# A change to a kernel

A Trainium2 kernel in Tile for eight cores. Each change is traced through the code before it is run; then its result is given, and at the end why.

## The inputs

From the reference program:

~~~python
kernel_name = 'mk_adaln_ffn_d1_seqx_r4_7fd389'
~~~

The reference program's inputs, by name, type and shape, before any split over the cores:

~~~text
x: bfloat16 [16, 256, 512]
cond_2048: bfloat16 [16, 512]
L0_cond_Wq: bfloat16 [256, 256]
L0_cond_Wk: bfloat16 [256, 256]
L0_cond_Wv: bfloat16 [256, 256]
L0_cond_b: bfloat16 [1]
L0_ffn_w_gate_up: bfloat16 [4096, 512]
L0_ffn_w_proj: bfloat16 [512, 2048]
~~~

## The kernel

This version passes the check below.

~~~python
import concourse.tile as tile
import concourse.bass as bass
from concourse import mybir
from concourse.masks import make_identity
BF = mybir.dt.bfloat16
F32 = mybir.dt.float32
I32 = mybir.dt.int32
U16 = mybir.dt.uint16
AF = mybir.ActivationFunctionType
ALU = mybir.AluOpType
AX = mybir.AxisListType
GROUP = [list(range(8))]
EPS = 1.1920928955078125e-07
SAFE = 300.0
def input_shard_spec():
    c = ("core_a", "core_b", "hbm")
    return {
        "x": (c, None, None),
        "cond_2048": (c, None),
        "L0_ffn_w_gate_up": (c, None),
        "L0_ffn_w_proj": (None, c),
    }
def kernel(tc, ins, outs):
    nc = tc.nc
    out = outs[0]
    x, cond = ins["x"], ins["cond_2048"]
    with tc.sbuf_pool(name="cs", bufs=1) as cs, \
         tc.sbuf_pool(name="wk", bufs=2) as wk, \
         tc.psum_pool(name="ps3", bufs=1) as ps3, \
         tc.psum_pool(name="ps1", bufs=2) as ps1, \
         tc.psum_pool(name="psV", bufs=1) as psV, \
         tc.psum_pool(name="psG", bufs=2) as psG, \
         tc.manual_schedule():
        wqkv = cs.tile([128, 3, 2, 256], BF, name="wqkv")
        xt = cs.tile([128, 4, 512], BF, name="xt")
        wg = cs.tile([128, 3072], BF, name="wg")
        mr = cs.tile([2, 512], BF, name="mr")
        xr = x[:, :, :].rearrange("b (k p) t -> p b k t", p=128)
        wsrc = ins["L0_ffn_w_gate_up"][:, :].rearrange("(a p) d -> p a d", p=128)
        wdst = wg[:, 0:2048].rearrange("p (a d) -> p a d", a=4)
        nc.scalar.dma_start(out=wqkv[:, 1, 0], in_=ins["L0_cond_Wk"][0:128, :])
        nc.scalar.dma_start(out=mr[:], in_=cond[:, :])
        nc.sync.dma_start(out=wqkv[:, 0, 0], in_=ins["L0_cond_Wq"][0:128, :])
        nc.sync.dma_start(out=xt[:, 0:2], in_=xr[:, 0])
        nc.sync.dma_start(out=wdst[:, 0:2], in_=wsrc[:, 0:2])
        for i, n in enumerate(("L0_cond_Wq", "L0_cond_Wk")):
            nc.sync.dma_start(out=wqkv[:, i, 1], in_=ins[n][128:256, :])
        nc.sync.dma_start(out=wqkv[:, 2], in_=ins["L0_cond_Wv"][:, :].rearrange("(a p) c -> p a c", p=128))
        nc.sync.dma_start(out=wdst[:, 2:4], in_=wsrc[:, 2:4])
        nc.sync.dma_start(out=xt[:, 2:4], in_=xr[:, 1])
        nc.sync.dma_start(out=wg[:, 2048:3072].rearrange("p (a d) -> p a d", a=4),
                          in_=ins["L0_ffn_w_proj"][:, :].rearrange("(a p) d -> p a d", p=128))
        warm = cs.tile([128, 512], BF, name="warm")
        nc.vector.memset(warm[:], 0.0)
        one = cs.tile([128, 1], F32, name="one")
        nc.vector.memset(one[:], 1.0)
        ones_bf = cs.tile([128, 1], BF, name="ones_bf")
        nc.vector.memset(ones_bf[:], 1.0)
        mhalf = cs.tile([128, 1], F32, name="mhalf")
        nc.vector.memset(mhalf[:], -0.5)
        tdum = cs.tile([128, 1], F32, name="tdum")
        nc.scalar.activation(tdum[:], one[:], AF.Exp)
        ident = cs.tile([128, 128], BF, name="ident")
        make_identity(nc, ident[:])
        pidx = cs.tile([128, 1], I32, name="pidx")
        nc.gpsimd.iota(pidx[:], pattern=[[0, 1]], base=0, channel_multiplier=1)
        jidx = cs.tile([128, 128], I32, name="jidx")
        nc.gpsimd.iota(jidx[:], pattern=[[1, 128]], base=0, channel_multiplier=0)
        ph = cs.tile([128, 1], I32, name="ph")
        nc.vector.tensor_scalar(ph[:], pidx[:], 4, None, op0=ALU.arith_shift_right)
        par = cs.tile([128, 1], I32, name="par")
        nc.vector.tensor_scalar(par[:], ph[:], 1, None, op0=ALU.bitwise_and)
        jh = cs.tile([128, 128], I32, name="jh")
        nc.vector.tensor_scalar(jh[:], jidx[:], 4, None, op0=ALU.arith_shift_right)
        phf = cs.tile([128, 1], F32, name="phf")
        nc.vector.tensor_copy(phf[:], ph[:])
        eo = cs.tile([128, 2], F32, name="eo")
        nc.vector.tensor_scalar(eo[:, 0:1], par[:], 0, None, op0=ALU.is_equal)
        nc.vector.tensor_scalar(eo[:, 1:2], par[:], 1, None, op0=ALU.is_equal)
        bdiag = cs.tile([128, 128], F32, name="bdiag")
        nc.vector.tensor_scalar(bdiag[:], jh[:], phf[:, 0:1], None, op0=ALU.is_equal)
        b64 = cs.tile([128, 128], BF, name="b64")
        nc.vector.memset(b64[:], 0.0)
        nc.vector.memset(b64[0:64, 0:64], 1.0)
        nc.vector.memset(b64[64:128, 64:128], 1.0)
        ones2 = cs.tile([2, 128], BF, name="ones2")
        nc.vector.memset(ones2[:], 1.0)
        ones_sq = cs.tile([128, 128], BF, name="ones_sq")
        nc.gpsimd.memset(ones_sq[:], 1.0)
        gall = cs.tile([128, 4], F32, name="gall")
        qmx = cs.tile([128, 4], F32, name="qmx")
        kmx = cs.tile([128, 4], F32, name="kmx")
        idf2 = cs.tile([2, 2], F32, name="idf2")
        nc.vector.tensor_copy(idf2[:], ident[0:2, 0:2])
        wps = ps3.tile([128, 3, 512], F32, name="wps", tag="t3")
        for _ in range(7):
            nc.tensor.matmul(wps[:, 0], warm[:, 0:128], warm[:], start=True, stop=True)
        def warm_pe(n, pool, tag):
            d = pool.tile([128, 512], F32, name="warmps", tag=tag)
            for _ in range(n):
                nc.tensor.matmul(d[:], warm[:, 0:128], warm[:], start=True, stop=True)
        wT = cs.tile([128, 3, 2, 256], BF, name="wT")
        def wtrans(parts, pool, tag, copy):
            tp = pool.tile([128, len(parts), 2, 128], BF, name="tp", tag=tag)
            for n, (i, ob) in enumerate(parts):
                for cb in range(2):
                    nc.tensor.transpose(tp[:, n, cb], wqkv[:, i, ob, cb * 128:(cb + 1) * 128], ident[:])
            (i, ob), (j, ob2) = parts[0], parts[-1]
            if i == j:
                dst = wT[:, i].rearrange("p c (o f) -> p o c f", o=2)[:, ob:ob2 + 1]
            else:
                dst = wT[:, i:j + 1, :, ob * 128:(ob + 1) * 128]
            if copy is nc.scalar:
                nc.scalar.copy(dst, tp[:])
            else:
                copy.tensor_copy(dst, tp[:])
        mcol = cs.tile([128, 10], F32, name="mcol")
        eff = cs.tile([2, 512], BF, name="eff")
        gd = cs.tile([2, 2], BF, name="gd")
        ge = cs.tile([128, 2, 2], F32, name="ge")
        def mask_a():
            a0 = cs.tile([2, 512], F32, name="a0")
            mm = cs.tile([2, 1], F32, name="mm")
            am = cs.tile([2, 1], F32, name="am")
            gv = cs.tile([2, 1], F32, name="gv")
            nc.vector.tensor_reduce(out=mm[:], in_=mr[:], op=ALU.max, axis=AX.X)
            nc.vector.tensor_scalar(am[:], mm[:], -1.0, 1.0, op0=ALU.mult, op1=ALU.add)
            nc.vector.tensor_scalar(gv[:], am[:], 0.0, None, op0=ALU.is_equal)
            nc.vector.tensor_scalar(gd[:], ident[0:2, 0:2], gv[:, 0:1], None, op0=ALU.mult)
            nc.vector.tensor_scalar(a0[:], mr[:], -1.0, 1.0, op0=ALU.mult, op1=ALU.add)
            nc.vector.tensor_scalar(eff[:], a0[:], am[:, 0:1], None, op0=ALU.is_equal)
        qs, ks, vs, yT = {}, {}, {}, {}
        BV = dict(pool=psV, tag="v")
        BG = dict(pool=psG, tag="g")
        qst = {}
        def qk_mm(c, i, pool=psG, tag="g"):
            b, ob = divmod(c, 2)
            osl = slice(ob * 128, ob * 128 + 128)
            qp = pool.tile([128, 512], F32, name="qk"[i] + "p", tag=tag)
            for cb in range(2):
                nc.tensor.matmul(qp[:], wT[:, i, cb, osl], xt[:, 2 * b + cb], start=cb == 0, stop=cb == 1)
            return qp
        def rmax(out, in_):
            nc.vector.tensor_reduce(out=out, in_=in_, op=ALU.max, axis=AX.X, apply_absolute_value=True)
        def gq(c):
            return mcol[:, 8 + c // 2:9 + c // 2]
        def q_part(c, bank):
            qp = qk_mm(c, 0, **bank)
            qs[c] = cs.tile([128, 512], BF, name=f"qt{c}")
            if c > 2:
                nc.scalar.copy(qs[c][:], qp[:])
            else:
                nc.vector.tensor_copy(qs[c][:], qp[:])
        kps, krs = {}, {}
        def k_mm(c, bank):
            kps[c] = qk_mm(c, 1, **bank)
        def k_evac(c):
            kp = kps[c]
            ke = cs.tile([128, 2, 512], BF, name=f"ke{c}")
            kr = cs.tile([128, 512], BF, name=f"kr{c}")
            if c > 2:
                nc.scalar.activation(kr[:], kp[:], AF.Copy, scale=gq(c))
            else:
                nc.vector.tensor_scalar(kr[:], kp[:], gq(c), None, op0=ALU.mult)
            for p in range(2):
                nc.gpsimd.tensor_scalar(ke[:, p], kr[:], eo[:, p:p + 1], None, op0=ALU.mult)
            ks[c], krs[c] = ke, kr
        def k_part(c, bank):
            k_mm(c, bank)
            k_evac(c)
        def q_max(c):
            rmax(qmx[:, c:c + 1], qs[c][:])
        def k_max(c):
            rmax(kmx[:, c:c + 1], krs[c][:] if c else ks[c][:].rearrange("p a t -> p (a t)"))
        def qkv_first():
            mps = psV.tile([128, 8], F32, name="mps", tag="v")
            qp = qk_mm(0, 0)
            gps = ps1.tile([128, 2], F32, name="gps", tag="t1")
            nc.tensor.matmul(gps[:], ones2[:], gd[:], start=True, stop=True)
            kp = qk_mm(0, 1)
            for kb in range(4):
                nc.tensor.matmul(mps[:, 2 * kb:2 * kb + 2], eff[:, kb * 128:(kb + 1) * 128], ident[0:2, 0:2],
                                 start=True, stop=True)
            qt = cs.tile([128, 512], BF, name="qt0")
            ke = cs.tile([128, 2, 512], BF, name="ke0")
            qs[0], ks[0] = qt, ke
            nc.scalar.copy(qt[:], qp[:])
            nc.vector.tensor_tensor(ge[:], eo[:].unsqueeze(1).broadcast_to([128, 2, 2]),
                                    gps[:].unsqueeze(2).broadcast_to([128, 2, 2]), op=ALU.mult)
            for p, lo, hi in ((0, 0, 128), (0, 128, 512), (1, 0, 512)):
                nc.vector.tensor_scalar(ke[:, p, lo:hi], kp[:, lo:hi], ge[:, 0, p:p + 1], None, op0=ALU.mult)
                if lo == 0 and p == 0:
                    nc.scalar.copy(mcol[:, 0:8], mps[:])
                    nc.scalar.copy(mcol[:, 8:10], gps[:])
        fl = cs.tile([128, 16], F32, name="fl")
        fl_all = cs.tile([128, 8, 16], F32, name="fl_all")
        unsafe = cs.tile([128, 1], I32, name="unsafe")
        okc = cs.tile([128, 1], BF, name="okc")
        qk = cs.tile([128, 4], F32, name="qk")
        def flag_qk():
            nc.vector.tensor_mul(qk[:], qmx[:], kmx[:])
        def flag_rows():
            bp = psV.tile([128, 4], F32, name="bp", tag="v")
            nc.tensor.matmul(bp[:], bdiag[:], qk[:], start=True, stop=True)
            nc.vector.tensor_scalar(gall[:], bp[:], SAFE, None, op0=ALU.is_le)
            oks = cs.tile([128, 1], F32, name="oks")
            nc.vector.tensor_reduce(out=oks[:], in_=gall[:], op=ALU.add, axis=AX.X)
            nc.vector.tensor_copy(okc[:], oks[:])
        def flag():
            n = psV.tile([128, 1], F32, name="nsafe", tag="v")
            nc.tensor.matmul(n[:], ones_sq[:], okc[:], start=True, stop=True)
            nc.vector.tensor_scalar(fl[:], n[:].broadcast_to([128, 16]), 511.5, None, op0=ALU.is_lt)
            with tc.collective(replica_groups=GROUP, shared_outs=[fl_all[:]], sems=1) as cc:
                inc = cc.remote_dma_broadcast_einops(fl_all[:], fl[:], remote_sem=cc.sems[0],
                                                     repeat="R p f -> S p R f")
                cc.wait_inc(cc.sems[0], inc, acquire=[fl_all[:]])
        def flag_any():
            nc.vector.tensor_reduce(out=unsafe[:], in_=fl_all[:, :, 0], op=ALU.max, axis=AX.X)
        def vproj(b, h, pool=psG, tag="g"):
            if h == 0:
                va = cs.tile([128, 4, 16, 17], BF, name=f"va{b}")
                vs[b] = va
                nc.gpsimd.tensor_copy(va[:, :, :, 16],
                                      mcol[:, b:8:2].unsqueeze(2).broadcast_to([128, 4, 16]))
            va = vs[b]
            vp = pool.tile([128, 2, 16, 16], F32, name="vp", tag=tag)
            for j in range(2):
                tb = 2 * h + j
                for cb in range(2):
                    nc.tensor.matmul(vp[:, j].rearrange("p a d -> p (a d)"),
                                     xt[:, 2 * b + cb, tb * 128:(tb + 1) * 128], wT[:, 2, cb],
                                     start=cb == 0, stop=cb == 1)
            nc.vector.tensor_tensor(va[:, 2 * h:2 * h + 2, :, 0:16], vp[:],
                                    mcol[:, 4 * h + b:4 * h + b + 3:2].unsqueeze(2).unsqueeze(3)
                                    .broadcast_to([128, 2, 16, 16]), op=ALU.mult)
        sc, pt = {}, {}
        def scores(k):
            c, pr, kb = k // 8, (k % 8) // 4, k % 4
            t3 = ps3.tile([128, 3, 512], F32, name="t3")
            t1 = ps1.tile([128, 512], F32, name="t1")
            for i in range(4):
                r = 32 * i
                nc.tensor.matmul(t3[:, i] if i < 3 else t1[:], ks[c][r:r + 32, pr, kb * 128:(kb + 1) * 128],
                                 qs[c][r:r + 32], start=True, stop=True)
            sc[k] = (t3, t1)
        def exp_a(k):
            p = wk.tile([128, 4, 512], BF, name="p", bufs=9)
            nc.scalar.activation(p[:, 0:3], sc[k][0][:], AF.Exp, scale=0.25)
            pt[k] = p
        def exp_b(k):
            nc.scalar.activation(pt[k][:, 3], sc[k][1][:], AF.Exp, scale=0.25)
        pvt = {}
        def pv_head(c, pr, i):
            b, ob = divmod(c, 2)
            if i == 0:
                pvt[c, pr] = psV.tile([128, 4, 4, 17], F32, name="pv", tag="v")
            pv = pvt[c, pr]
            k0 = 8 * c + 4 * pr
            for qb in range(4):
                for kb in range(4):
                    nc.tensor.matmul(pv[:, qb, i], pt[k0 + kb][:, i, qb * 128:(qb + 1) * 128],
                                     vs[b][:, kb, 8 * ob + 2 * i + pr], start=kb == 0, stop=kb == 3)
            if i == 3:
                if pr == 0:
                    yT[c] = cs.tile([128, 4, 2, 64], BF, name=f"y{c}")
                y = yT[c]
                rc = wk.tile([128, 4, 4], F32, name="rc")
                nc.vector.reciprocal(rc[:], pv[:, :, :, 16])
                nc.vector.tensor_tensor(y[:, :, pr].rearrange("p q (h d) -> p q h d", d=16),
                                        pv[:, :, :, 0:16], rc[:].unsqueeze(3).broadcast_to([128, 4, 4, 16]),
                                        op=ALU.mult)
        def exact_attention(c):
            b, ob = divmod(c, 2)
            kp = qk_mm(c, 1, **BV)
            mx = wk.tile([128, 4, 512], BF, name="mx", tag="p", bufs=9)
            kx, qh, px, pxt = (mx[:, n] for n in range(4))
            nc.vector.tensor_scalar(kx, kp[:], gq(c), None, op0=ALU.mult)
            bias = wk.tile([2, 512], BF, name="bias", bufs=1)
            nc.vector.tensor_scalar(bias[:], eff[:], -1.0, 1e30, op0=ALU.add, op1=ALU.mult)
            sel = wk.tile([2, 128], BF, name="sel", bufs=1)
            nc.vector.tensor_scalar(sel[:], ones2[:], idf2[:, b:b + 1], None, op0=ALU.mult)
            yf = yT[c][:].rearrange("p q e d -> p (q e d)")
            vf = vs[b][:].rearrange("p k h d -> p k (h d)")
            with tc.For_i(0, 32, 1) as it:
                h, qb = it // 4, it % 4
                nc.vector.tensor_scalar(qh, qs[c][:], bdiag[:, bass.ds(h * 16, 1)], None, op0=ALU.mult)
                sp = psV.tile([128, 512], F32, name="sx", tag="v")
                nc.tensor.matmul(sp[:], qh[:, bass.ds(qb * 128, 128)], kx, start=True, stop=False)
                nc.tensor.matmul(sp[:], sel[:], bias[:], start=False, stop=True)
                nm = wk.tile([128, 1], F32, name="nm", bufs=1)
                nc.vector.tensor_reduce(out=nm[:], in_=sp[:], op=ALU.max, axis=AX.X)
                nc.vector.tensor_scalar(nm[:], nm[:], -0.25, None, op0=ALU.mult)
                nc.scalar.activation(px, sp[:], AF.Exp, bias=nm[:, 0:1], scale=0.25)
                tp = psV.tile([128, 512], BF, name="pxt", tag="v")
                for kb in range(4):
                    nc.tensor.transpose(tp[:, kb * 128:(kb + 1) * 128], px[:, kb * 128:(kb + 1) * 128], ident[:])
                nc.vector.tensor_copy(pxt, tp[:])
                pv = psV.tile([128, 17], F32, name="pvx", tag="v")
                for kb in range(4):
                    nc.tensor.matmul(pv[:], pxt[:, kb * 128:(kb + 1) * 128],
                                     vf[:, kb, bass.ds(h * 17 + 136 * ob, 17)], start=kb == 0, stop=kb == 3)
                rc = wk.tile([128, 1], F32, name="rcx", bufs=1)
                nc.vector.reciprocal(rc[:], pv[:, 16:17])
                nc.vector.tensor_scalar(yf[:, bass.ds(qb * 128 + (h % 2) * 64 + (h // 2) * 16, 16)], pv[:, 0:16],
                                        rc[:, 0:1], None, op0=ALU.mult)
        def exact_ffn(c):
            yc = yT[c][:].rearrange("p q e (i d) -> p q i e d", d=16)
            with tc.For_i(0, 8, 1) as t:
                for n in range(2):
                    wf = WA[n][:].rearrange("p r f -> p (r f)")
                    gu = psV.tile([128, 2, 128], F32, name="gux", tag="v")
                    for i in range(2):
                        for kb in range(4):
                            o = (t // 2) * 1024 + (t % 2) * 128 + (4096 * i + 256 * kb)
                            nc.tensor.matmul(gu[:, i], wf[:, bass.ds(o, 128)], yc[:, kb], start=kb == 0, stop=kb == 3)
                    th = wk.tile([128, 256], BF, name="tanh", bufs=3)[:, 0:128]
                    nc.scalar.activation(th, gu[:, 0], AF.Tanh)
                    sl = wk.tile([128, 256], BF, name="sl", bufs=3)[:, 0:128]
                    nc.vector.scalar_tensor_tensor(sl, th, 1.0, gu[:, 0], op0=ALU.add, op1=ALU.mult)
                    hd = hT[c][:, bass.ds(8 * n + t, 1)].rearrange("p j f -> p (j f)")
                    h2 = h2T[c][:, bass.ds(8 * n + t, 1)].rearrange("p j f -> p (j f)")
                    nc.vector.tensor_tensor(hd, sl, gu[:, 1], op=ALU.mult)
                    nc.vector.tensor_tensor(h2, hd, hd, op=ALU.mult)
        WA = [cs.tile([128, 8, 1024], BF, name=f"WA{i}") for i in range(3)]
        wst = {}
        def w_load(i, evac, pool=psG, tag="g"):
            tp = pool.tile([128, 1024], BF, name="tpw", tag=tag)
            for j in range(8):
                if i < 2:
                    src = wg[:, (2 * i + j % 2) * 512 + (j // 2) * 128:][:, 0:128]
                else:
                    src = wg[:, 2048 + (j % 4) * 256 + (j // 4) * 128:][:, 0:128]
                nc.tensor.transpose(tp[:, j * 128:(j + 1) * 128], src, ident[:])
            raw = wk.tile([128, 1024], BF, name="wraw")
            ab = wk.tile([128, 1024], BF, name="wabs")
            wst[i] = [raw, ab]
            if evac == "act":
                nc.scalar.copy(raw[:], tp[:])
            else:
                nc.vector.tensor_copy(raw[:], tp[:])
                w_abs(i)
        def w_abs(i):
            raw, ab = wst[i]
            nc.vector.tensor_scalar(ab[:].bitcast(U16), raw[:].bitcast(U16), 0x7FFF, None, op0=ALU.bitwise_and)
        def w_scale(i, j, pool=psG, tag="g"):
            raw, ab = wst[i][0:2]
            if j == 0:
                wst[i].append(wk.tile([128, 1024], BF, name="whalf"))
            half = wst[i][2]
            sp = pool.tile([128, 512], F32, name="sp", tag=tag)
            nc.tensor.matmul(sp[:], b64[:], ab[:, j * 512:(j + 1) * 512], start=True, stop=True)
            nc.vector.tensor_scalar(half[:, j * 512:(j + 1) * 512], sp[:], 1.0 / 128.0, 0.5e-8,
                                    op0=ALU.mult, op1=ALU.max)
        def w_gt(i):
            raw, ab, half = wst[i]
            nc.vector.tensor_tensor(ab[:], ab[:], half[:], op=ALU.is_gt)
        def w_sign(i):
            raw, ab, half = wst[i]
            nc.vector.tensor_scalar(raw[:].bitcast(U16), raw[:].bitcast(U16), 0x8000, None, op0=ALU.bitwise_and)
            nc.vector.tensor_tensor(raw[:].bitcast(U16), raw[:].bitcast(U16), half[:].bitcast(U16),
                                    op=ALU.bitwise_or)
        def w_send(i, eng):
            raw, ab, half = wst[i]
            mine = cs.tile([128, 1024], BF, name=f"mine{i}")
            eng.tensor_tensor(mine[:], raw[:], ab[:], op=ALU.mult)
            with tc.collective(replica_groups=GROUP, shared_outs=[WA[i][:]], sems=1) as cc:
                inc = cc.remote_dma_broadcast_einops(WA[i][:], mine[:], remote_sem=cc.sems[0],
                                                     repeat="R p f -> S p R f")
                cc.wait_inc(cc.sems[0], inc, acquire=[WA[i][:]])
        hT, h2T, gut = {}, {}, {}
        HBS = ((0, 1, 4, 5), (8, 9, 12, 13), (2, 3, 6, 7), (10, 11, 14, 15))
        def gu_mm(hc, u, tail=False, bank=None):
            c, pr = divmod(hc, 2)
            if pr == 0 and u == 0 and c not in hT:
                hT[c] = wk.tile([128, 16, 128], BF, name="h")
                h2T[c] = wk.tile([128, 16, 128], BF, name="h2")
            if bank:
                gt = bank["pool"].tile([128, 512], F32, name="gux", tag=bank["tag"])
            elif tail and u % 2:
                gt = ps1.tile([128, 512], F32, name="gu1", tag="t1")
            else:
                gt = psG.tile([128, 512], F32, name="gu", tag="g")
            gu = gt[:].rearrange("p (a f) -> p a f", a=8)
            ysl = yT[c][:, :, pr]
            for i in range(8):
                hb = HBS[u][i % 4]
                r = hb // 4 + (4 if i >= 4 else 0)
                wv = WA[(hb % 4) // 2][:, r].rearrange("p (k f) -> p k f", k=4)
                for kb in range(4):
                    nc.tensor.matmul(gu[:, i], wv[:, kb, (hb % 2) * 128:(hb % 2) * 128 + 128], ysl[:, kb],
                                     start=kb == 0, stop=kb == 3)
            gut[hc, u] = gu
        def gu_act(hc, u, last=False):
            c, pr = divmod(hc, 2)
            gu = gut[hc, u]
            th = wk.tile([128, 256], BF, name="tanh", bufs=3)[:].rearrange("p (a f) -> p a f", a=4)
            nc.scalar.activation(th, gu[:, 0:4], AF.Tanh)
            sl = wk.tile([128, 256], BF, name="sl", bufs=3)[:].rearrange("p (a f) -> p a f", a=4)
            nc.vector.scalar_tensor_tensor(sl, th, 1.0, gu[:, 0:4], op0=ALU.add, op1=ALU.mult)
            hd = hT[c][:, 4 * u:4 * u + 4].rearrange("p j (i e d) -> p j i e d", e=2, d=16)[:, :, :, pr]
            h2d = h2T[c][:, 4 * u:4 * u + 4].rearrange("p j (i e d) -> p j i e d", e=2, d=16)[:, :, :, pr]
            nc.vector.tensor_tensor(hd, sl.rearrange("p j (i d) -> p j i d", d=16),
                                    gu[:, 4:8].rearrange("p j (i d) -> p j i d", d=16), op=ALU.mult)
            (nc.vector if last else nc.gpsimd).tensor_tensor(h2d, hd, hd, op=ALU.mult)
        ppt, invt, sst = {}, {}, {}
        def sumsq(c, lo=0, hi=16, tail=False):
            if lo == 0:
                sst[c] = (ps1 if tail else psV).tile([128, 1], F32, name="ss", tag="t1" if tail else "v")
            ss = sst[c]
            for hb in range(lo, hi):
                nc.tensor.matmul(ss[:], h2T[c][:, hb], ones_bf[:], start=hb == 0, stop=hb == 15)
            if hi == 16:
                v = wk.tile([128, 1], F32, name="v")
                nc.vector.tensor_scalar(v[:], ss[:], 0.25 / 2048.0, EPS / 16.0, op0=ALU.mult, op1=ALU.add)
                if c not in invt:
                    invt[c] = cs.tile([128, 1], F32, name=f"inv{c}")
                nc.gpsimd.tensor_tensor(invt[c][:], v[:], mhalf[:], op=ALU.pow)
        def proj(c, lo, hi, d0, d1, pool=None, tag="v"):
            if lo == 0:
                ppt[c, d0] = (pool or psV).tile([128, d1 - d0], F32, name="pp", tag=tag)[:]
            for j in range(lo, hi):
                hb = HBS[j // 4][j % 4]
                o = (hb % 2) * 512
                nc.tensor.matmul(ppt[c, d0], hT[c][:, j], WA[2][:, hb // 2, o + d0:o + d1],
                                 start=j == 0, stop=j == 15)
        ot, evt = {}, {}
        def scale_res(c, d0, d1):
            if c not in ot:
                ot[c] = cs.tile([128, 512], BF, name=f"o{c}")
            nc.vector.scalar_tensor_tensor(ot[c][:, d0:d1], ppt[c, d0], invt[c][:, 0:1], xt[:, c, d0:d1],
                                           op0=ALU.mult, op1=ALU.add)
        def projq(c, q):
            proj(c, 0, 16, q * 128, q * 128 + 128)
            scale_res(c, q * 128, q * 128 + 128)
        def store(c, d0, d1):
            b, ob = divmod(c, 2)
            dst = out[:, ob * 128:(ob + 1) * 128, d0:d1].rearrange("(r b) p t -> b p r t", b=2)
            nc.sync.dma_start(out=dst[b], in_=evt[c, d0][:])
        def bcast(cc, i, c, d0, d1):
            return cc.remote_dma_broadcast_einops(evt[c, d0][:], ot[c][:, d0:d1], remote_sem=cc.sems[i],
                                                  repeat="R p f -> S p R f")
        def new_every(c, d0=0, d1=512):
            if (c, d0) not in evt:
                evt[c, d0] = cs.tile([128, 8, d1 - d0], BF, name=f"every{c}_{d0}")
            return evt[c, d0][:]
        def send(c):
            with tc.collective(replica_groups=GROUP, shared_outs=[new_every(c)], sems=1) as cc:
                inc = bcast(cc, 0, c, 0, 512)
                cc.wait_inc(cc.sems[0], inc, acquire=[evt[c, 0][:]])
            store(c, 0, 512)
        mask_a()
        wtrans([(0, 0)], psG, "g", nc.scalar)
        wtrans([(1, 0)], psG, "g", nc.scalar)
        for _ in range(1):
            nc.tensor.matmul(wps[:, 1], warm[:, 0:128], warm[:], start=True, stop=True)
        qkv_first()
        scores(0)
        exp_a(0)
        w_load(0, "dve")
        wtrans([(2, 0), (2, 1)], psV, "v", nc.scalar)
        exp_b(0)
        fill = {k: [] for k in range(64)}
        post = {k: [] for k in range(64)}
        def at(k, fn, *a, **kw):
            fill[k].append((fn, a, kw))
        at(1, warm_pe, 2, **BV)
        at(2, warm_pe, 2, **BV)
        at(4, warm_pe, 2, **BG)
        at(0, w_scale, 0, 0)
        at(0, w_scale, 0, 1)
        at(0, vproj, 0, 0)
        at(0, vproj, 0, 1)
        at(0, w_gt, 0)
        at(0, w_sign, 0)
        at(0, w_send, 0, nc.vector)
        at(1, w_load, 1, "dve")
        at(2, wtrans, [(0, 1), (1, 1)], psV, "v", nc.vector)
        at(3, w_scale, 1, 0)
        at(3, w_scale, 1, 1)
        at(3, w_gt, 1)
        at(3, w_sign, 1)
        at(3, w_send, 1, nc.vector)
        at(4, q_part, 1, BG)
        at(4, k_mm, 1, BG)
        at(4, k_evac, 1)
        at(6, w_load, 2, "dve", **BV)
        at(7, w_scale, 2, 0, **BV)
        at(9, w_scale, 2, 1, **BV)
        at(9, w_gt, 2)
        at(10, q_part, 2, BV)
        at(10, w_sign, 2)
        at(10, w_send, 2, nc.gpsimd)
        at(11, k_part, 2, BV)
        at(13, vproj, 1, 0, **BV)
        at(15, vproj, 1, 1, **BV)
        at(14, q_part, 3, BV)
        at(19, k_part, 3, BV)
        at(22, flag_rows)
        at(23, flag)
        for c in range(2):
            at(8 * c + 17, sumsq, c)
        bg = {k: fill[k] for k in fill}
        fill = {k: [] for k in range(64)}
        for hc in range(8):
            c, pr = divmod(hc, 2)
            at(4 * hc + 4, pv_head, c, pr, 2)
            at(4 * hc + 4, pv_head, c, pr, 3)
        for k in range(40):
            fill[k].extend(bg[k])
        late = []
        for hc in range(8):
            for u in range(4):
                k = 4 * hc + 6 + u
                if k < 32:
                    at(k, gu_mm, hc, u)
                    post[k + 1].append((hc, u))
                else:
                    late.append((hc, u))
        for k, fn, c in ((9, q_max, 0), (10, q_max, 1), (12, k_max, 0), (13, k_max, 1), (14, q_max, 2), (15, k_max, 2),
                         (19, q_max, 3), (20, k_max, 3)):
            at(k, fn, c)
        at(20, flag_qk)
        for c in range(3):
            for q, k in enumerate((17, 18, 21, 22)):
                if c < 2:
                    at(8 * c + k, projq, c, q)
        def exact_all():
            with tc.If(nc.values_load(unsafe[0:1, 0:1], min_val=0, max_val=1) == 1):
                for d in (hT, h2T):
                    hx = wk.tile([128, 4, 512], BF, name="hx", tag="p", bufs=9)
                    for c in range(4):
                        d[c] = hx[:].rearrange("p a (b t) -> p (a b) t", b=4)
                for c in range(4):
                    exact_attention(c)
                    exact_ffn(c)
                    sumsq(c)
                    proj(c, 0, 16, 0, 512)
                    scale_res(c, 0, 512)
                    if c == 3:
                        evt[c, 0] = evt[0, 0]
                    send(c)
        at(23, send, 0)
        at(30, flag_any)
        at(31, send, 1)
        at(31, sumsq, 2)
        at(31, projq, 2, 0)
        for hc in range(8):
            c, pr = divmod(hc, 2)
            at(4 * hc + 3, pv_head, c, pr, 0)
            at(4 * hc + 3, pv_head, c, pr, 1)
        for k in range(32):
            if k:
                exp_a(k)
                for cu in post[k]:
                    gu_act(*cu)
                exp_b(k)
            if k < 31:
                scores(k + 1)
            for fn, a, kw in fill[k]:
                fn(*a, **kw)
        for cu in post[32]:
            gu_act(*cu)
        for fn, a, kw in fill[32]:
            fn(*a, **kw)
        parts = ((2, 0, 512), (3, 0, 256), (3, 256, 512))
        with tc.collective(replica_groups=GROUP, shared_outs=[new_every(*p) for p in parts], sems=3) as cc:
            for q in range(1, 4):
                pool, tag = ((psG, "g"), (ps1, "t1"), (psV, "v"))[q - 1]
                proj(2, 0, 16, q * 128, q * 128 + 128, pool, tag)
                scale_res(2, q * 128, q * 128 + 128)
            inc = bcast(cc, 0, *parts[0])
            cc.wait_inc(cc.sems[0], inc, acquire=[evt[2, 0][:]])
            store(*parts[0])
            prev = None
            for j, (hc, u) in enumerate(late):
                gu_mm(hc, u, tail=True)
                if prev:
                    gu_act(*prev)
                prev = (hc, u)
            gu_act(*prev, last=True)
            proj(3, 0, 12, 0, 256)
            sumsq(3, 0, 12, tail=True)
            sumsq(3, 12, 16, tail=True)
            proj(3, 12, 16, 0, 256)
            scale_res(3, 0, 256)
            inc = bcast(cc, 1, *parts[1])
            proj(3, 0, 16, 256, 512, pool=psG, tag="g")
            scale_res(3, 256, 512)
            inc2 = bcast(cc, 2, *parts[2])
            cc.wait_inc(cc.sems[1], inc, acquire=[evt[3, 0][:]])
            store(*parts[1])
            cc.wait_inc(cc.sems[2], inc2, acquire=[evt[3, 256][:]])
            store(*parts[2])
        exact_all()
~~~

## The check

Each version is built for the chip and then run in the instruction-level simulator with its race detector on. The run must end, and the outputs must be finite and agree with the reference within bounds. A version can fail by a data race, a semaphore race, a deadlock, NaN or inf, wrong values, a read of memory that it has not written, or a refusal by the build. The simulator fills memory that was never written with NaN and refuses most reads of bytes that still belong to an earlier tile. Tile gives a tile its slot at its first write; tiles of one tag take their slots in the order in which the code first writes them, while other ready work may be reordered; a deadlock over slots is found when the kernel is built.

## Change 1, to the kernel above

~~~diff
--- before.py
+++ after.py
@@ -497,8 +497,8 @@
         at(19, k_part, 3, BV)
         at(22, flag_rows)
         at(23, flag)
-        for c in range(2):
-            at(8 * c + 17, sumsq, c)
+        at(17, projq, 0, 0)
+        at(22, sumsq, 1)
         bg = {k: fill[k] for k in fill}
         fill = {k: [] for k in range(64)}
         for hc in range(8):
@@ -510,7 +510,7 @@
         late = []
         for hc in range(8):
             for u in range(4):
-                k = 4 * hc + 6 + u
+                k = 4 * hc + (6 if hc < 2 else 5) + u
                 if k < 32:
                     at(k, gu_mm, hc, u)
                     post[k + 1].append((hc, u))
@@ -519,11 +519,15 @@
         for k, fn, c in ((9, q_max, 0), (10, q_max, 1), (12, k_max, 0), (13, k_max, 1), (14, q_max, 2), (15, k_max, 2),
                          (19, q_max, 3), (20, k_max, 3)):
             at(k, fn, c)
+        at(16, sumsq, 0)
+        at(17, projq, 0, 1)
+        at(18, projq, 0, 2)
         at(20, flag_qk)
+        at(21, projq, 0, 3)
         for c in range(3):
-            for q, k in enumerate((17, 18, 21, 22)):
-                if c < 2:
-                    at(8 * c + k, projq, c, q)
+            for q, k in enumerate((14, 17, 18, 21)):
+                if c == 1:
+                    at(8 + k, projq, c, q)
         def exact_all():
             with tc.If(nc.values_load(unsafe[0:1, 0:1], min_val=0, max_val=1) == 1):
                 for d in (hT, h2T):
@@ -539,11 +543,11 @@
                     if c == 3:
                         evt[c, 0] = evt[0, 0]
                     send(c)
-        at(23, send, 0)
+        at(22, send, 0)
         at(30, flag_any)
-        at(31, send, 1)
-        at(31, sumsq, 2)
-        at(31, projq, 2, 0)
+        at(30, send, 1)
+        at(30, sumsq, 2)
+        at(30, projq, 2, 0)
         for hc in range(8):
             c, pr = divmod(hc, 2)
             at(4 * hc + 3, pv_head, c, pr, 0)
~~~

### Trace

1. The hunks in order.
 - Hunk 1: `at(8 * c + 17, sumsq, c)` for c = 0, 1 leaves `bg` (slots 17 and 25). `projq 0 0` enters `bg` at 17 and `sumsq 1` at 22. Touches psV tag "v", `h2T`, `invt`, `ot[0]`.
 - Hunk 2: gu_mm for hc ≥ 2 comes one slot earlier, at `4*hc+5+u`. Touches psG "g", `post`, `late`, wk "h"/"h2".
 - Hunk 3: `sumsq 0` goes to 16, `projq 0` q=1,2,3 to 17, 18, 21, and `projq 1` q=0..3 to 22, 25, 26, 29.
 - Hunk 4: `send 0` moves from 23 to 22; `send 1`, `sumsq 2` and `projq 2 0` move from 31 to 30. Touches the collectives, `every0_0`, `every1_0`.

2. Order inside a slot. The second `fill` gets the `pv_head` calls i=2,3 first (slot 4hc+4), then `fill[k].extend(bg[k])`, then gu_mm, the max calls, `sumsq 0` with the remaining projq of c=0 and 1 and `flag_qk`, then `send 0`, `flag_any`, `send 1`, `sumsq 2` and `projq 2 0`, and last `pv_head` i=0,1 (slot 4hc+3). In the main loop `exp_a(k)`, then `post[k]`, then `scores(k + 1)`, then `fill[k]` are emitted.

3. Is `yT` ready for the earlier gu_mm? `pv_head` i=3 of hc writes `y[:, :, pr]` in slot 4hc+4, and the new gu_mm starts at 4hc+5. For hc=2: y at 12, gu_mm at 13. For hc=7: y at 32, and its gu_mm slots are 33 to 36, so all four go to `late`, emitted after fill[32]. The producer comes first each time.

4. Run the slots. hc=0: 6..9. hc=1: 10..13. hc=2: 13..16. hc=3: 17..20. hc=4: 21..24. hc=5: 25..28. hc=6: 29, 30, 31, with u=3 at 32 failing `if k < 32`, hence late. `late` is (6,3), (7,0), (7,1), (7,2), (7,3). Slot 31 posts into `post[32]`, which `for cu in post[32]` drains. No unit is lost or doubled.

5. Slot 13 holds two gu_mm: (1,3) and (2,0). Do they exceed psG with bufs=2? `gu_act(1,2)` is in post[13], before fill[13], so its tile has its last reader already emitted. The two new tiles take both "g" slots. The remaining work of slot 13 is `vproj 1 0` on BV and `k_max 1`, neither asking for "g". post[14] reads (1,3) and (2,0) in that order, and only afterwards does fill[14] write gu(2,1). There is no wait on a later instruction. The `tanh` and `sl` tiles (bufs=3) are written and read within each `gu_act`, so two calls in a row fit.

6. Wk tags "h" and "h2" have two slots for `hT[0..3]`. `hT[2]` is created in fill[21] by gu_mm(4,0), but a slot is taken at first write, which is `gu_act(4,0)` in post[22]. Is `hT[0]` finished by then? Its readers are projq 0 at 17, 17, 18 and 21: `at(21, projq, 0, 3)` comes after gu_mm in fill[21], yet before post[22]. It closes by one slot. `h2T[0]` is read last by `sumsq 0` at 16.

7. The same for `hT[3]`: gu_mm(6,0) at 29, first write in post[30]. The readers of `hT[1]` are projq 1 at 8+14=22, 25, 26 and 29. The last is in fill[29], ahead of post[30]. `h2T[1]` ends at sumsq 1, slot 22. So neither reuse makes a cycle.

8. Are the sums taken over complete data?
 - sumsq 0 at 16: the last unit of c=0 is (1,3), acted at 14.
 - sumsq 1 at 22: the last unit is (3,3), gu_mm at 20, acted at 21.
 - sumsq 2 at 30: the last unit is (5,3), gu_mm at 28, acted at 29.
 
 The squares run on GpSimd and the matmul on TensorE; they are ordinary accesses to the tile `h2T`, so Tile tracks the dependency.

9. Does each `scale_res` have `invt` first? projq(0,0) is in bg[17], after sumsq 0 in 16. projq(1,0) is in slot 22 after bg[22], where `sumsq 1` stands. projq(2,0) follows sumsq 2 in slot 30. The `if c == 1` filter leaves c=0 to the explicit four calls, q=0 in bg and q=1..3 outside; all 512 columns of `ot[0]` are written.

10. psV has one slot, so could a tile be asked for while `pv` is open? `pv` is open from the end of slot 4hc+3 to the head of slot 4hc+4. In 15→16, 19→20, 23→24, 27→28 and 31→32 the last work of the first slot is `pv_head` i=0,1 and the first of the next is i=2,3. sumsq 0 at 16 follows the closing pair of hc=3. Slot 22 runs flag_rows, sumsq 1, projq(1,0), each a complete write and read. Slot 30 runs sumsq 2 and projq(2,0), finished before `pv_head` of hc=7 in 31. Every group of sumsq and projq has its bank to itself while it accumulates, and its first matmul carries `start` at hb==0 or j==0. The Trainium skill warns that a second first_mm in one bank would clear an open group's bits; here no second group opens in that bank.

11. WA[2] is read from slot 17 by projq; `w_send 2` is in slot 10 with `acquire=[WA[i][:]]`, unchanged. The reads of WA[0] by hc=2 from 13 and of WA[1] from 15 follow sends at 0 and 3.

12. `send 0` at 22 now precedes `flag` at 23. Is `ot[0]` complete? Its last quarter is in slot 21. `send 1` at 30 follows projq(1,3) at 29. Both write fresh `cs` buffers, `every0_0` and `every1_0`, with no earlier local access. Each collective before the tail has its own `sems=1` wait with its own `inc`, and the tail has `sems=3` with one wait for each of its three sends; the eight cores run the same program, so they keep one order: w_sends, send 0, flag, send 1, the tail, and then the sends of `exact_all` if its branch is taken. No core waits on something a peer emits after its own wait. How semaphores are assigned between collectives is not printed.

13. `flag_rows` at 22 reads `qk` from `flag_qk` at 20, unchanged. `flag_any` at 30 reads `fl_all` after the acquire in slot 23.

14. The tail. `late` has five units; `u % 2` sends (6,3) to ps1, (7,0) to psG, (7,1) to ps1, (7,2) to psG, (7,3) to ps1. Each is acted one step later, so at most two are live across the two pools. ps1 was last used by the scores t1 tiles, whose final reader is exp_b(31). `proj(2, ...)` for q=1..3 uses `invt[2]` from slot 30 and `hT[2]`, still held. `hT[3]` gets its (6,0..2) parts in 30..32 and the rest in the loop and the `gu_act(*prev, last=True)` after it, before `sumsq(3, ...)`.

15. Weighing. No fault came out of the trace. The riskiest new access is the first write of `hT[2]` in post[22] over the slot of `hT[0]`; `at(21, projq, 0, 3)` closes it by one slot. The doubled "g" use in slot 13 is next, closed by post[14]. The remaining doubt is the reordered collectives, whose internals are not printed. The forecast is that this version will pass.

Verdict before the run: it passes the check (chance of passing: 88 in 100).

### Result

The version passed the check.

## Why change 1 passed

A near version deadlocked:

~~~text
concourse.bass_interp.DeadlockException: Deadlock detected!
Tile h_1654 (needed by I-1713, InstTensorTensor from kernel.py::402) is waiting for a slot of tag 'h' (without tag= or offset=, a tile's tag is its name) of pool 'wk' (bufs=2); all of that tag's slots are held by h_1042, h_494.
Tile ss_1728 (needed by I-1729, InstMatmult from kernel.py::411) is waiting for a slot of tag 'v' of pool 'psV' (bufs=1); all of that tag's slots are held by bp_1722.
If the tiles on a line above must be live at the same time, raise bufs= for their tag or give some of them another tag.
[cut]
~~~

From that version to this one:

~~~diff
--- before.py
+++ after.py
@@ -498,6 +498,6 @@
         at(22, flag_rows)
         at(23, flag)
-        for c in range(2):
-            at((17, 22)[c], sumsq, c)
+        at(17, projq, 0, 0)
+        at(22, sumsq, 1)
         bg = {k: fill[k] for k in fill}
         fill = {k: [] for k in range(64)}
@@ -520,9 +520,13 @@
                          (19, q_max, 3), (20, k_max, 3)):
             at(k, fn, c)
+        at(16, sumsq, 0)
+        at(17, projq, 0, 1)
+        at(18, projq, 0, 2)
         at(20, flag_qk)
+        at(21, projq, 0, 3)
         for c in range(3):
             for q, k in enumerate((14, 17, 18, 21)):
-                if c < 2:
-                    at((17, 18, 21, 22)[q] if c == 0 else 8 + k, projq, c, q)
+                if c == 1:
+                    at(8 + k, projq, c, q)
         def exact_all():
             with tc.If(nc.values_load(unsafe[0:1, 0:1], min_val=0, max_val=1) == 1):
@@ -540,5 +544,5 @@
                         evt[c, 0] = evt[0, 0]
                     send(c)
-        at(23, send, 0)
+        at(22, send, 0)
         at(30, flag_any)
         at(30, send, 1)
~~~

The tight place is the two-slot tag "h" of `wk`. `hT[2]` takes a slot at its first write, the `hd` product of `gu_act(4,0)` in `post[22]`. With `hT[0]` and `hT[1]` holding both slots, that write waits until every reader of `hT[0]` is done, so no such reader may in turn wait on Vector work emitted behind that write. `at(21, projq, 0, 3)` puts the last reader one slot before that write.

The near version shows what this prevents. Its `(17, 18, 21, 22)[q] if c == 0` put `projq(0, 3)` in fill[22], after `post[22]`. The message names `h_1654`, needed by I-1713 (an InstTensorTensor), with the slots held by `h_1042` and `h_494`: likely `hT[2]`, `hT[1]` and `hT[0]`.

The second line likely closes the cycle. `ss_1728` of `sumsq 1` waits for the single "v" slot held by `bp_1722` of `flag_rows`. The reader that frees `bp` is a Vector `tensor_scalar` emitted after the stalled Vector product, and `projq(0, 3)` stands on TensorE behind `ss`.

The kernel before change 1 also had `projq(0, 3)` in 22, but there `gu_mm(4, 0)` was in 22 and its act in `post[23]`. The slot rule is given with the check; the message confirms it. `hT[3]` is safe likewise: `projq(1, 3)` in 29, first write in `post[30]`.

On a chip. No chip run of this version is shown, and a pass in the simulator leaves that open.

The trace in hindsight. Step 6 decided it: it placed the first write of `hT[2]` in post[22] and the last read of `hT[0]` in slot 21, the one-slot margin whose loss deadlocked the near version. Step 7 did the same for `hT[3]`.

Step 14 is false in "ps1 was last used by the scores t1 tiles, whose final reader is exp_b(31)". `((psG, "g"), (ps1, "t1"), (psV, "v"))[q - 1]` gives `proj(2, ...)` with q=2 a later "t1" tile, read by `scale_res(2, 256, 384)` before the late units. The conclusion stands.

Steps 6 and 7 name only `projq` as reader of `hT`. The squares `h2d` in `gu_act` read it too, at the latest in post[14] for `hT[0]` and post[21] for `hT[1]`, so the last readers they name are still right.

Step 12 left the assignment of semaphores between collectives open; the pass shows only that it caused no fault in the simulator.

To carry over. Under `manual_schedule`, when units that first write a tile of a two-slot tag move a slot earlier, find the last reader of the tile whose slot it is to take and check that this reader does not wait on work emitted behind that first write, as one later in the same slot can.
